# A change to a kernel

A Trainium2 kernel in raw Bass. Each change is traced through the code before it is run; then its result is given, and at the end why.

## The inputs

The reference program's inputs, by name, type and shape:

~~~text
x: float32 [8, 100, 512]
ctx_1024: float32 [8, 722, 512]
mask_Bx1x1xS2_ik0: int32 [8, 1, 1, 722]
g_xattn: float32 [2]
g_ffn: float32 [2]
L0_xattn_Wq: float32 [512, 512]
L0_xattn_Wk: float32 [512, 512]
L0_xattn_Wv: float32 [512, 512]
L0_xattn_Wp: float32 [512, 512]
L0_xattn_bp: float32 [512]
L0_xattn_ln_g: float32 [32]
L0_xattn_ln_b: float32 [32]
L0_ffn_gate_weight: float32 [32, 512]
L0_ffn_e_score_correction_bias: float32 [32]
L0_ffn_experts_gate_up: float32 [32, 512, 512]
L0_ffn_experts_down: float32 [32, 512, 256]
L0_ffn_shared_gate_w: float32 [512, 512]
L0_ffn_shared_up_w: float32 [512, 512]
L0_ffn_shared_down_w: float32 [512, 512]
L1_xattn_Wq: float32 [512, 512]
L1_xattn_bq: float32 [512]
L1_xattn_Wk: float32 [512, 512]
L1_xattn_bk: float32 [512]
L1_xattn_Wv: float32 [512, 512]
L1_xattn_bv: float32 [512]
L1_xattn_Wo: float32 [512, 512]
L1_xattn_bo: float32 [512]
L1_ffn_w_router: float32 [8, 512]
L1_ffn_w_gate: float32 [1024, 512]
L1_ffn_w_down: float32 [8, 512, 1024]
~~~

## The kernel

This version passes the check below. Parts that the changes do not touch are left out, as marked.

~~~python
from contextlib import ExitStack
import concourse.bass as bass
from concourse import mybir
F32 = mybir.dt.float32
F32R = mybir.dt.float32r
I32 = mybir.dt.int32
ALU = mybir.AluOpType
ACT = mybir.ActivationFunctionType
AX = mybir.AxisListType.X
P = 128
B, SQ, SK, D = 8, 100, 722, 512
NT = B * SQ
NK = D // P
H = 16
HD = D // H
GH = P // HD
NG = H // GH
KC = -(-SK // P)
KTAIL = SK - (KC - 1) * P
KHALF = (362, 360)
KOFF = 512 - KHALF[0]
LN_EPS = 1e-5
L0_SCALE = 8.0 / HD
L1_SCALE = float(1.0 / (HD ** 0.5))
# ... lines 25 to 33 left out
PRIMED = 1
def prime(eng, *sems):
    for s in sems:
        eng.sem_inc(s, PRIMED)
class Chain:
    def __init__(self, eng, sem):
        self.eng, self.sem, self.n = eng, sem, 0
    def step(self, ins):
        self.n += 1
        ins.then_inc(self.sem, 1)
        self.eng.wait_ge(self.sem, self.n)
def key_halves():
    return ((0, KHALF[0], KOFF), (KHALF[0], KHALF[1], 512))
def chunk_rows(c):
    return P if c < KC - 1 else KTAIL
def project_context(nc, sem, A, S):
    with ExitStack() as ctx:
        sb = lambda name, shape, dt=F32: ctx.enter_context(nc.sbuf_tensor(name, shape, dt))
        ps = lambda name, shape: ctx.enter_context(nc.psum_tensor(name, shape, F32))
# ... lines 53 to 56 left out
        w_mean = sb("w_mean", [P, NK * H])
        ctx_raw = sb("ctx_raw", [P, NK, SK])
        ctx_hi = [sb(f"ctx_hi{i}", [P, NK, SK], F32R) for i in range(2)]
        ctx_lo = [sb(f"ctx_lo{i}", [P, NK, SK], F32R) for i in range(2)]
        mask_raw = sb("mask_raw", [P, SK], I32)
        keep = sb("keep", [P, SK])
        sq = sb("sq", [P, SK])
        lnv = sb("lnv", [P, SK])
        k0n = sb("k0n", [P, SK])
        k0f = sb("k0f", [P, SK])
        k1f = sb("k1f", [P, SK])
        kst = [[sb(f"kst{L}_{part}", [P, SK], F32R) for part in "hl"] for L in range(2)]
# ... lines 69 to 73 left out
        row = slice(KOFF, KOFF + SK)
# ... lines 75 to 79 left out
        mask_in = sem("pc_mask_in")
# ... lines 81 to 93 left out
        v_order = [(L, c) for L in range(2) for c in range(KC)]
        @block.sync
        def _(sp):
            prime(sp, *k_stored, *v_stored)
# ... lines 98 to 103 left out
            with sp.Fori(0, B // 2) as it:
                for par in range(2):
                    n = it * 2 + par
                    sp.wait_ge(k1f_done, n * NK + PRIMED)
                    sp.dma_start(mask_raw[:], A["mask"][bass.ds(n, 1), :].broadcast_to([P, SK])).then_inc(mask_in, 16)
                    sp.wait_ge(ctx_split, (n + 1) * NK)
                    sp.dma_start(ctx_raw[:], A["ctxT"][n + 1]).then_inc(ctx_in, 16)
                    for m in range(NK):
                        r = n * NK + m
                        for q in (3 * m, 3 * m + 1, 3 * m + 2):
# ... lines 114 to 116 left out
                            sp.dma_start(S["V"][L][n, c * P:c * P + w, :], vst[0:w, q % 2]).then_inc(v_stored[q % 2], 16)
                        for L in range(2):
                            sp.wait_ge(hi_done[L], r + 1 + PRIMED)
                            sp.wait_ge(lo_done[L], r + 1 + PRIMED)
                            for part in range(2):
                                sp.dma_start(S["K"][L][part, m * P:(m + 1) * P, n, :], kst[L][part][:].bitcast(F32)).then_inc(k_stored[L], 16)
            for L in range(2):
                sp.wait_ge(k_stored[L], 2 * 16 * B * NK + PRIMED)
                sp.wait_ge(v_stored[L], 16 * B * KC + PRIMED)
        @block.tensor
        def _(pe):
            prime(pe, v_done)
            def product(out, wt, k, cols, first, last):
                wh, wl, xh, xl = wt
                nc.tensor.matmul(out, wh, xh, start=first, stop=False)
                nc.tensor.matmul(out, wh, xl, start=False, stop=False)
                return nc.tensor.matmul(out, wl, xh, start=False, stop=last)
            def k_chunk(L, m, par, done):
                name = f"k{L}"
                for col, w, at in key_halves():
                    for k in range(NK):
                        ws = slice(m * P, (m + 1) * P)
                        ins = product(psK[L][:, at:at + w],
                                      (w_hi[name][:, k, ws], w_lo[name][:, k, ws],
                                       ctx_hi[par][:, k, col:col + w], ctx_lo[par][:, k, col:col + w]),
# ... lines 142 to 155 left out
            with pe.Fori(0, B // 2) as it:
                for par in range(2):
                    n = it * 2 + par
                    pe.wait_ge(ctx_split, (n + 1) * NK)
                    for m in range(NK):
# ... lines 161 to 166 left out
                        for col, w, at in key_halves():
                            ins = nc.tensor.matmul(psR[:, at:at + w], head_mean[:], sq[:, col:col + w], start=True, stop=True)
# ... lines 169 to 174 left out
        def _(act):
            prime(act, ln_done, *hi_done)
            for i, n in enumerate(w_names):
# ... lines 178 to 181 left out
                nc.scalar.copy(w_hi[n][:], w_raw[:, i % 2]).then_inc(w_hid, 1)
            act.wait_ge(ctx_in, 16)
            for k in range(NK):
                nc.scalar.copy(ctx_hi[0][:, k, :], ctx_raw[:, k, :]).then_inc(ctx_hid, 1)
            with act.Fori(0, B // 2) as it:
                for par in range(2):
# ... lines 188 to 190 left out
                    for m in range(NK):
                        r = n * NK + m
                        act.wait_ge(k0_done, r + 1)
                        nc.scalar.activation(sq[:], psK[0][:, row], ACT.Square).then_inc(sq_done, 1)
                        nc.scalar.copy(ctx_hi[1 - par][:, m, :], ctx_raw[:, m, :]).then_inc(ctx_hid, 1)
                        act.wait_ge(var_done, r + 1)
                        act.wait_ge(k0n_done, r + PRIMED)
                        nc.scalar.activation(lnv[:], psR[:, row], ACT.Ln, bias=S["eps"][:, 0:1]).then_inc(ln_done, 1)
                        act.wait_ge(ln_done, r + 1 + PRIMED)
                        nc.scalar.activation(lnv[:], lnv[:], ACT.Exp, scale=-0.5).then_inc(rstd_done, 1)
                        for L, f_done, kf in ((0, k0f_done, k0f), (1, k1f_done, k1f)):
                            act.wait_ge(f_done, r + 1 + L * PRIMED)
                            act.wait_ge(k_stored[L], 32 * r + PRIMED)
                            nc.scalar.copy(kst[L][0][:], kf[:]).then_inc(hi_done[L], 1)
        @block.gpsimd
        def _(pool):
            prime(pool, *lo_done)
# ... lines 208 to 210 left out
            with pool.Fori(0, B // 2) as it:
# ... lines 212 to 223 left out
        def _(dve):
            prime(dve, k0n_done, k1f_done, *v_copied)
            link = Chain(dve, dch).step
            dve.wait_ge(w_in[0], 16)
            heads = w_raw[:, 0].rearrange("p c (h d) -> p (c h) d", d=HD)
            link(nc.vector.tensor_reduce(w_mean[:], heads, axis=AX, op=ALU.add))
            link(nc.vector.tensor_scalar(w_mean[:], w_mean[:], 1.0 / HD, None, ALU.mult))
            nc.vector.tensor_tensor(heads, heads, w_mean[:].unsqueeze(2).broadcast_to([P, NK * H, HD]), ALU.subtract).then_inc(w_hid, 1)
# ... lines 232 to 234 left out
            with dve.Fori(0, B // 2) as it:
                for par in range(2):
                    n = it * 2 + par
                    dve.wait_ge(mask_in, 16 * (n + 1))
                    nc.vector.tensor_scalar(keep[:], mask_raw[:], 0.0, None, ALU.not_equal).then_inc(keep_done, 1)
                    dve.wait_ge(keep_done, n + 1)
                    for m in range(NK):
# ... lines 242 to 251 left out
                        nc.vector.tensor_tensor(k0n[:], psK[0][:, row], lnv[:], ALU.mult).then_inc(k0n_done, 1)
# ... lines 253 to 255 left out
                        nc.vector.tensor_scalar(k0f[:], k0n[:], S["cols"][:, C_LNG:C_LNG + 1], S["cols"][:, C_LNB:C_LNB + 1],
                                                ALU.mult, ALU.add).then_inc(k0f_done, 1)
                        dve.wait_ge(k1_done, r + 1)
                        dve.wait_ge(lo_done[1], r + PRIMED)
                        nc.vector.scalar_tensor_tensor(k1f[:], psK[1][:, row], S["cols"][:, C_BK + m:C_BK + m + 1], keep[:],
                                                       ALU.add, ALU.mult).then_inc(k1f_done, 1)
                        v_out(3 * m + 2)
def norm_and_transpose(nc, sem, tag, S, T, ps_t):
# ... lines 264 to 268 left out
    def vector(dve, link):
# ... lines 270 to 280 left out
        link(nc.vector.tensor_tensor(t, y, y, ALU.mult))
        link(nc.vector.tensor_tensor(t, t, var, ALU.mult))
        link(nc.vector.tensor_scalar(t, t, -0.5, 1.5, ALU.mult, ALU.add))
        link(nc.vector.tensor_tensor(t, t, y, ALU.mult))
        for b in range(B):
            nc.vector.tensor_scalar(xn[:, b, :], x[:, b, :], mv[:, b, 0:1], t[:, b:b + 1], ALU.subtract, ALU.mult).then_inc(xn_done, 1)
# ... lines 287 to 289 left out
    def scalar(act):
# ... lines 291 to 293 left out
        nc.scalar.activation(rs[:, 2 * B:3 * B], rs[:, B:2 * B], ACT.Exp, scale=-0.5).then_inc(y_done, 1)
        for b in range(0, B, 2):
            act.wait_ge(xt_done, b + 1)
            nc.scalar.copy(xT[:, :, b * SQ:(b + 1) * SQ], ps_t[b % nps][:, 0:NK * SQ].rearrange("p (c t) -> p c t", c=NK)).then_inc(xT_done, 1)
    def tensor(pe):
        for b in range(B):
# ... lines 300 to 302 left out
            for c in range(NK):
                ins = nc.tensor.transpose(ps_t[b % nps][:, c * SQ:(c + 1) * SQ], xn[:, b, c * P:(c + 1) * P], S["ident"][0:SQ, 0:SQ])
# ... lines 305 to 309 left out
def queries(nc, sem, L, A, S):
    HALF = NT // 2
    tag = f"q{L}"
    with ExitStack() as ctx:
        sb = lambda name, shape, dt=F32: ctx.enter_context(nc.sbuf_tensor(f"{tag}_{name}", shape, dt))
        ps = lambda name, shape: ctx.enter_context(nc.psum_tensor(f"{tag}_{name}", shape, F32))
        T = norm_tiles(sb)
        xT = T["xT"]
        wq = sb("wq", [P, NK, D])
        w_mean = sb("w_mean", [P, NK * H])
# ... lines 320 to 333 left out
        steps = [(m, h) for m in range(NK) for h in range(2)]
        @block.sync
        def _(sp):
            sp.dma_start(wq[:], A[f"wT_q{L}"].rearrange("(c p) n -> p c n", p=P)).then_inc(w_in, 16)
            for i, (m, h) in enumerate(steps):
                sp.wait_ge(lo_done, i + 1)
                sp.wait_ge(hi_done, i + 1)
                for part, t in enumerate((q_hi, q_lo)):
                    sp.dma_start(S["Q"][part, m * P:(m + 1) * P, h * HALF:(h + 1) * HALF], t[i % 2][:].bitcast(F32)).then_inc(q_stored[i % 2], 16)
            for i in range(2):
                sp.wait_ge(q_stored[i], 32 * len(steps) // 2)
        @block.tensor
        def _(pe):
            n_tensor(pe)
            pe.wait_ge(xT_done, B)
            pe.wait_ge(w_done, 1)
            def variance(i):
                pe.wait_ge(sq_done, i + 1)
                if i >= 2:
                    pe.wait_ge(ln_done, i - 1)
                nc.tensor.matmul(ps_r[i % 2][:, 0:HALF], S["head_mean"][:], sq[:, i % 2], start=True, stop=True).then_inc(var_done, 1)
            for i, (m, h) in enumerate(steps):
                if i >= 2:
                    pe.wait_ge(qf_done, i - 1)
                for k in range(NK):
                    ins = nc.tensor.matmul(ps_q[i % 2][:, 0:HALF], wq[:, k, m * P:(m + 1) * P],
                                           xT[:, k, h * HALF:(h + 1) * HALF], start=k == 0, stop=k == NK - 1)
                ins.then_inc(q_done, 1)
                if L == 0:
                    variance(i)
        @block.scalar
        def _(act):
            n_scalar(act)
            for i in range(len(steps)):
                if L == 0:
                    act.wait_ge(q_done, i + 1)
                    if i >= 2:
                        act.wait_ge(var_done, i - 1)
                    nc.scalar.activation(sq[:, i % 2], ps_q[i % 2][:, 0:HALF], ACT.Square).then_inc(sq_done, 1)
                    act.wait_ge(var_done, i + 1)
                    if i >= 2:
                        act.wait_ge(qf_done, i - 1)
                    nc.scalar.activation(lnv[:, i % 2], ps_r[i % 2][:, 0:HALF], ACT.Ln, bias=S["eps"][:, 0:1]).then_inc(ln_done, 1)
                    act.wait_ge(ln_done, i + 1)
                    nc.scalar.activation(lnv[:, i % 2], lnv[:, i % 2], ACT.Exp, scale=-0.5).then_inc(rstd_done, 1)
                act.wait_ge(qf_done, i + 1)
                if i >= 2:
                    act.wait_ge(q_stored[i % 2], 32 * (i // 2))
                nc.scalar.copy(q_hi[i % 2][:], qf[:, i % 2]).then_inc(hi_done, 1)
        @block.vector
        def _(dve):
            link = Chain(dve, dch).step
            dve.wait_ge(w_in, 16)
            if L == 0:
                heads = wq[:].rearrange("p c (h d) -> p (c h) d", d=HD)
                link(nc.vector.tensor_reduce(w_mean[:], heads, axis=AX, op=ALU.add))
                link(nc.vector.tensor_scalar(w_mean[:], w_mean[:], 1.0 / HD, None, ALU.mult))
                link(nc.vector.tensor_scalar(gb[:], S["cols"][:, C_LNG:C_LNB + 1], L0_SCALE, None, ALU.mult))
                nc.vector.tensor_tensor(heads, heads, w_mean[:].unsqueeze(2).broadcast_to([P, NK * H, HD]), ALU.subtract).then_inc(w_done, 1)
            else:
                nc.vector.memset(gb[:], 0.0).then_inc(w_done, 1)
            n_vector(dve, link)
            for i, (m, h) in enumerate(steps):
                if i >= 2:
                    dve.wait_ge(hi_done, i - 1)
                    dve.wait_ge(lo_done, i - 1)
                if L == 0:
                    dve.wait_ge(rstd_done, i + 1)
                    link(nc.vector.tensor_tensor(qn[:, i % 2], ps_q[i % 2][:, 0:HALF], lnv[:, i % 2], ALU.mult))
                    nc.vector.tensor_scalar(qf[:, i % 2], qn[:, i % 2], gb[:, 0:1], gb[:, 1:2], ALU.mult, ALU.add).then_inc(qf_done, 1)
                else:
                    dve.wait_ge(q_done, i + 1)
                    nc.vector.tensor_scalar(qf[:, i % 2], ps_q[i % 2][:, 0:HALF], S["cols"][:, C_BQ + m:C_BQ + m + 1], -L1_SCALE,
                                            ALU.add, ALU.mult).then_inc(qf_done, 1)
                dve.wait_ge(hi_done, i + 1)
                if i >= 2:
                    dve.wait_ge(q_stored[i % 2], 32 * (i // 2))
                nc.vector.tensor_tensor(q_lo[i % 2][:], qf[:, i % 2], q_hi[i % 2][:], ALU.subtract).then_inc(lo_done, 1)
def attention(nc, sem, L, A, S):
    tag = f"a{L}"
# ... lines 414 to 428 stand in the diff
        rep = sb("rep", [SQ, P])
        rinvT = sb("rinvT", [P, SQ])
        psS = [ps(f"s{i}", [P, 1024]) for i in range(2)]
# ... lines 432 to 450 stand in the diff
                if L:
# ... lines 452 to 596 stand in the diff
def output(nc, sem, L, A, S):
    tag = f"o{L}"
    with ExitStack() as ctx:
        sb = lambda name, shape, dt=F32: ctx.enter_context(nc.sbuf_tensor(f"{tag}_{name}", shape, dt))
        wo, bias, t = sb("wo", [P, NK, D]), sb("bias", [SQ, D]), sb("t", [SQ, 2, D])
        psY = [ctx.enter_context(nc.psum_tensor(f"{tag}_y{i}", [P, 512], F32)) for i in range(B)]
        w_in, y_done, dch, x_done = sem(tag + "_w_in"), sem(tag + "_y"), sem(tag + "_dch"), sem(tag + "_x")
        block = ctx.enter_context(nc.Block())
        @block.sync
        def _(sp):
            sp.dma_start(wo[:], A[f"wT_o{L}"].rearrange("(c p) n -> p c n", p=P)).then_inc(w_in, 16)
            sp.dma_start(bias[:], A[f"bo{L}"].broadcast_to([SQ, D])).then_inc(w_in, 16)
        @block.tensor
        def _(pe):
            pe.wait_ge(w_in, 32)
            for b in range(B):
                for k in range(NK):
                    ins = nc.tensor.matmul(psY[b][0:SQ, :], S["attnT"][:, k, b * SQ:(b + 1) * SQ], wo[:, k, :], start=k == 0, stop=k == NK - 1)
                ins.then_inc(y_done, 1)
        @block.vector
        def _(dve):
            link = Chain(dve, dch).step
            dve.wait_ge(w_in, 32)
            for b in range(B):
                dve.wait_ge(y_done, b + 1)
                link(nc.vector.tensor_tensor(t[:, b % 2], psY[b][0:SQ, :], bias[:], ALU.add))
                nc.vector.scalar_tensor_tensor(S["x"][:, b, :], t[:, b % 2], S["gates"][0:SQ, L:L + 1], S["x"][:, b, :],
                                               ALU.mult, ALU.add).then_inc(x_done, 1)
            dve.wait_ge(x_done, B)
def top_k(nc, link, vals, n, k, mx, gt, eq, ca, cb, cnt, sel):
    for b in range(B):
        ins = nc.vector.max(mx[:, b, :], vals[:, b, :])
    link(ins)
    thr = mx[:, :, k - 1:k].broadcast_to([SQ, B, n])
    nc.vector.tensor_tensor(gt, vals, thr, ALU.is_gt)
    link(nc.vector.tensor_tensor(eq, vals, thr, ALU.is_equal))
    src, dst, d = eq, ca, 1
    while d < n:
        nc.vector.tensor_copy(dst[:, :, 0:d], src[:, :, 0:d])
        link(nc.vector.tensor_tensor(dst[:, :, d:n], src[:, :, d:n], src[:, :, 0:n - d], ALU.add))
        src, dst, d = dst, (cb if dst is ca else ca), 2 * d
    link(nc.vector.tensor_reduce(cnt, gt, axis=AX, op=ALU.add))
    link(nc.vector.tensor_tensor(dst, src, cnt.unsqueeze(2).broadcast_to([SQ, B, n]), ALU.add))
    link(nc.vector.scalar_tensor_tensor(dst, dst, float(k), eq, ALU.is_le, ALU.mult))
    link(nc.vector.tensor_tensor(sel, dst, gt, ALU.add))
def positions(nc, dve, link, sh, pos, tot, cnt_e, ps_pos, ps_tot):
    view = lambda t: t[0:SQ, 0:B * sh[2]].rearrange("p (b e) -> p b e", b=B)
    link(nc.vector.tensor_copy(pos, view(ps_pos)))
    link(nc.vector.tensor_copy(tot, view(ps_tot)))
    for b in range(1, B):
        link(nc.vector.tensor_tensor(pos[:, b:, :], pos[:, b:, :], tot[:, b - 1:b, :].broadcast_to([SQ, B - b, sh[2]]), ALU.add))
    link(nc.vector.tensor_reduce(cnt_e, tot.rearrange("p b e -> p e b"), axis=AX, op=ALU.add))
def blocks(eng, first, end, step):
    n = end - first
    with eng.Fori(0, n // 2) as it:
        for i in range(2):
            step(it * 2 + (first + i), it + (first + i) // 2, (first + i) % 2)
    if n % 2:
        step(end - 1, (end - 1) // 2, (end - 1) % 2)
def experts(nc, sem, L, A, S, out):
    tag = f"f{L}"
    HALF = NT // 2
    E = (E0, E1)[L]
    NB = (MB0, E1)[L]
    HC = (I0 // P, NI1)[L]
    UB = (1, 2)[L]
    sh = [SQ, B, E]
    with ExitStack() as ctx:
        sb = lambda name, shape, dt=F32: ctx.enter_context(nc.sbuf_tensor(f"{tag}_{name}", shape, dt))
        bank = lambda name: ctx.enter_context(nc.psum_tensor(f"{tag}_{name}", [P, 512], F32))
        T = norm_tiles(sb)
        xT, xn = T["xT"], T["xn"]
        gate_w = sb("gate_w", [P, NK, E])
        sc, gt, eq, ca, cb, sel, pos, tot = (sb(n, sh) for n in ("sc", "gt", "eq", "ca", "cb", "sel", "pos", "tot"))
        mx, cnt = sb("mx", [SQ, B, 8]), sb("cnt", [SQ, B])
        cnt_e, nblk, base, base2 = (sb(n, [SQ, E]) for n in ("cnt_e", "nblk", "base", "base2"))
        block_no, oh, oh2 = sb("block_no", [SQ, NB]), sb("oh", [SQ, NB, E]), sb("oh2", [SQ, NB, E])
        block_at = sb("block_at", [SQ, NB])
        expert_f, expert_i = sb("expert_f", [SQ, NB]), sb("expert_i", [SQ, NB], I32)
        slot_w = sb("slot_w", [SQ, B, 2, E])
# ... lines 677 to 685 left out
        dn_w = [sb(f"dn_w{i}", [P, HC, D]) for i in range(2)]
        sg = sb("sg", [P, I0]) if L == 0 else None
        hid = [sb(f"hid{i}", [P, HC * P]) for i in range(2)]
        hidT = [sb(f"hidT{i}", [P, HC, P]) for i in range(2)]
# ... lines 690 to 704 left out
        logit_done, exp_done, sel_done, pos_done, lm_done, base_done = (sem(f"{tag}_{n}") for n in ("logit", "exp", "sel", "pos", "lm", "base"))
        up_in, dn_in = ([sem(f"{tag}_{n}{i}") for i in range(2)] for n in ("up_in", "dn_in"))
        x_stored, acc_set, zeroed = sem(tag + "_x_stored"), sem(tag + "_acc_set"), sem(tag + "_zeroed")
        picked_done, tok_done, onehot_done = sem(tag + "_picked"), sem(tag + "_tok"), sem(tag + "_onehot")
        ids_done, info_done, row_done, idx_done = (sem(f"{tag}_{n}") for n in ("ids", "info", "row", "idx"))
# ... lines 710 to 722 left out
        def _(sp):
# ... lines 724 to 730 left out
            sp.wait_ge(zeroed, 1)
# ... lines 732 to 738 left out
            def expert(t):
                return sp.value_load(expert_i[0:1, bass.ds(t, 1)], min_val=0, max_val=E0 - 1) if L == 0 else t
# ... lines 741 to 772 left out
        def _(pe):
# ... lines 774 to 781 left out
            if L == 0:
                pe.wait_ge(sh_in, 32)
                for u, (j, h) in enumerate(sh_units):
                    if u >= 2:
                        pe.wait_ge(shg_out, u - 1)
                    for which, banks, done in ((0, psU, sg_done), (1, psH, su_done)):
                        for k in range(NK):
                            at = which * 2 * I0 + j * P
                            ins = nc.tensor.matmul(banks[u % 2][:, 0:HALF], sh_up[:, k, at:at + P], xT[:, k, h * HALF:(h + 1) * HALF],
# ... lines 791 to 812 left out
            def x_transpose(t, c, i):
                pe.wait_ge(gathered[i], (c + 1) * 16)
                pe.wait_ge(xT_out, t + PRIMED)
                for k in range(NK):
                    ins = nc.tensor.transpose(psX[:, k * P:(k + 1) * P], xg[i][:, k * P:(k + 1) * P], S["ident"][:])
# ... lines 818 to 828 left out
            def h_transpose(t, c, i):
                pe.wait_ge((h_done, silu_done)[L], t + 1 + PRIMED)
                pe.wait_ge(hT_out, t + PRIMED)
                for j in range(HC):
                    ins = nc.tensor.transpose(psH[j // 4][:, j % 4 * P:(j % 4 + 1) * P], hid[i][:, j * P:(j + 1) * P], S["ident"][:])
                ins.then_inc(htr_done, 1)
            def down(t, c, i):
# ... lines 836 to 838 left out
                for j in range(HC):
                    ins = nc.tensor.matmul(psY[:], hidT[i][:, j, :], dn_w[i][:, j, :], start=j == 0, stop=j == HC - 1)
                ins.then_inc(dn_done, 1)
            def step(t, c, i, first=False, ids_too=True, x_too=True):
# ... lines 843 to 845 left out
                if not first:
# ... lines 847 to 855 left out
            step(0, 0, 0, first=True)
# ... lines 857 to 861 left out
        def _(act):
            prime(act, xT_out, hT_out, silu_done)
            n_scalar(act)
            act.wait_ge((logit_done, lm_done)[L], 1)
            if L == 0:
                nc.scalar.activation(sc[:], ps8[0:SQ, 0:B * E0].rearrange("p (b e) -> p b e", b=B), ACT.Exp, scale=-1.0).then_inc(exp_done, 1)
                for u, (j, h) in enumerate(sh_units):
# ... lines 869 to 873 left out
                    nc.scalar.copy(sh_u[:, u % 2], psH[u % 2][:, 0:HALF]).then_inc(shg_out, 1)
                for b in range(B):
                    act.wait_ge(shy_done, b + 1)
                    nc.scalar.copy(acc[:, b, :], psU[b % 2][0:SQ, :]).then_inc(shy_out, 1)
            else:
                nc.scalar.activation(sc[:], sc[:], ACT.Exp).then_inc(exp_done, 1)
            def x_out(t, c, i):
                act.wait_ge(xtr_done, t + 1)
                nc.scalar.copy(xgT[i][:].rearrange("p c t -> p (c t)"), psX[:]).then_inc(xT_out, 1)
            def step(t, c, i, x_too=True):
# ... lines 884 to 894 left out
                if L == 0:
                    nc.scalar.copy(hT, psH[0][:, 0:HC * P]).then_inc(hT_out, 1)
                else:
                    nc.scalar.copy(hT[:, 0:512], psH[0][:]).then_inc(hT_half, 1)
                    nc.scalar.copy(hT[:, 512:1024], psH[1][:]).then_inc(hT_out, 1)
# ... lines 900 to 903 left out
        def _(pool):
            prime(pool, added, waited)
            nc.gpsimd.memset(zero[:], 0.0).then_inc(zeroed, 1)
            if L == 0:
                for u, (j, h) in enumerate(sh_units):
                    pool.wait_ge(shg_out, u + 1)
                    pool.wait_ge(lm_done, u + 1)
                    nc.gpsimd.tensor_tensor(sh_h[:, j, h * HALF:(h + 1) * HALF], sh_g[:, u % 2], sh_u[:, u % 2], ALU.mult).then_inc(sh_done, 1)
            pool.wait_ge(x_stored, 32)
            pool.wait_ge(acc_set, 16 * (B + 1))
            def gather(t, c, i):
# ... lines 915 to 919 left out
                nc.gpsimd.indirect_dma_start(xg[i][:], None, x_rows[:, :], bass.IndirectOffsetOnAxis(ap=g_row[i][:, 0:1], axis=0))\
                    .then_inc(gathered[i], 16)
            def scatter(t, c, i):
# ... lines 923 to 927 left out
                nc.gpsimd.indirect_dma_start(acc_rows[:, :], bass.IndirectOffsetOnAxis(ap=s_row[i][:, 0:1], axis=0), yw[i][:], None,
# ... lines 929 to 940 left out
        def _(dve):
            prime(dve, info_done, yw_done, h_done)
# ... lines 943 to 945 left out
            nc.vector.tensor_scalar(block_at[:], block_no[:], float(P), None, ALU.mult)
# ... lines 947 to 950 left out
            if L == 0:
                dve.wait_ge(exp_done, 1)
# ... lines 953 to 961 left out
                link(nc.vector.tensor_tensor(by_group, by_group, gsel[:].rearrange("p b g -> p (b g)").unsqueeze(2)
                                             .broadcast_to([SQ, B * GRP0, gs]), ALU.mult))
                top_k(nc, link, sfc[:], E0, TOP0, mx, gt[:], eq[:], ca[:], cb[:], cnt[:], sel[:])
            else:
# ... lines 966 to 969 left out
                dve.wait_ge(exp_done, 1)
                link(nc.vector.tensor_reduce(cnt[:], sc[:], axis=AX, op=ALU.add))
                link(nc.vector.reciprocal(cnt[:], cnt[:]))
                link(nc.vector.tensor_tensor(sc[:], sc[:], cnt[:].unsqueeze(2).broadcast_to(sh), ALU.mult))
# ... lines 974 to 977 left out
            if L:
                link(nc.vector.scalar_tensor_tensor(sel[:], pos[:], float(CAP1), sel[:], ALU.is_le, ALU.mult))
            weight = slot_w[:, :, 1, :]
            link(nc.vector.tensor_tensor(sc[:], sel[:], sc[:], ALU.mult))
# ... lines 982 to 984 left out
            if L == 0:
                link(nc.vector.tensor_scalar(cnt[:], cnt[:], W0_SCALE, None, ALU.mult))
            link(nc.vector.tensor_tensor(weight, sc[:], cnt[:].unsqueeze(2).broadcast_to(sh), ALU.mult))
            ones_b = lambda t: t.unsqueeze(1).broadcast_to([SQ, NB, E])
            bno = block_no[:].unsqueeze(2).broadcast_to([SQ, NB, E])
            if L == 0:
# ... lines 991 to 993 left out
                src, dst, d = nblk, base, 1
                while d < E:
                    nc.vector.tensor_copy(dst[:, 0:d], src[:, 0:d])
                    link(nc.vector.tensor_tensor(dst[:, d:], src[:, d:], src[:, 0:E - d], ALU.add))
                    src, dst, d = dst, (base2 if dst is base else base), 2 * d
                first = dst
                link(nc.vector.tensor_tensor(oh2[:], bno, ones_b(src[:]), ALU.is_ge))
                link(nc.vector.tensor_tensor(first[:], src[:], nblk[:], ALU.subtract))
                link(nc.vector.tensor_tensor(oh[:], bno, ones_b(first[:]), ALU.is_ge))
                link(nc.vector.tensor_tensor(oh[:], oh[:], oh2[:], ALU.subtract))
                link(nc.vector.tensor_tensor(oh2[:], oh[:], ones_b(S["iota"][0:SQ, 0:E]), ALU.mult))
                link(nc.vector.tensor_reduce(expert_f[:], oh2[:], axis=AX, op=ALU.add))
                nc.vector.tensor_copy(expert_i[:], expert_f[:]).then_inc(base_done, 1)
            else:
                first = base
                link(nc.vector.tensor_copy(first[:], S["iota"][0:SQ, 0:E]))
                link(nc.vector.tensor_tensor(oh[:], bno, ones_b(first[:]), ALU.is_equal))
            link(nc.vector.scalar_tensor_tensor(pos[:], first[:].unsqueeze(1).broadcast_to(sh), float(P), pos[:], ALU.mult, ALU.add))
            link(nc.vector.tensor_tensor(slot_w[:, :, 0, :], pos[:], sel[:], ALU.mult))
            def slots(t, c, i):
                nc.vector.tensor_tensor(picked[:], slot_w[:].rearrange("p b s e -> p (b s) e"),
                                        oh[:, bass.ds(t, 1), :].broadcast_to([SQ, B * 2, E]), ALU.mult).then_inc(picked_done, 1)
# ... lines 1016 to 1019 left out
                nc.vector.scalar_tensor_tensor(onehot[i][:], S["iota1"][0:SQ, :].unsqueeze(1).broadcast_to([SQ, B, P]),
                                               block_at[:, bass.ds(t, 1)], tok[i][:, :, 0:1].broadcast_to([SQ, B, P]),
                                               ALU.add, ALU.is_equal).then_inc(onehot_done, 1)
            def rows(t, c, i):
                dve.wait_ge(ids_done, t + 1)
                nc.vector.tensor_copy(info[:, bass.ds(t, 1), :], psI[:, 0:3].unsqueeze(1)).then_inc(info_done, 1)
                dve.wait_ge(info_done, t + 1 + PRIMED)
                nc.vector.scalar_tensor_tensor(row_f[:], info[:, bass.ds(t, 1), 2], S["spare"][:, 1:2], info[:, bass.ds(t, 1), 1],
                                               ALU.mult, ALU.add).then_inc(row_done, 1)
                dve.wait_ge(row_done, t + 1)
                nc.vector.tensor_scalar(row_i[:, bass.ds(t, 1)], row_f[:], S["spare"][:, 0:1], None, ALU.add)
                nc.vector.tensor_scalar(g_row[i][:], row_f[:], S["spare"][:, 0:1], None, ALU.add).then_inc(idx_done, 1)
            def hidden(t, c, i):
                dve.wait_ge(silu_done, t + 1 + PRIMED)
                nc.vector.tensor_tensor(hid[i][:], sg[:], psU[0][:, I0:2 * I0], ALU.mult).then_inc(h_done, 1)
            def weighted(t, c, i):
                dve.wait_ge(dn_done, t + 1)
                dve.wait_ge(added, t + PRIMED)
                nc.vector.tensor_copy(s_row[i][:], row_i[:, bass.ds(t, 1)])
                nc.vector.tensor_scalar(yw[i][:], psY[:], info[:, bass.ds(t, 1), 0], None, ALU.mult).then_inc(yw_done, 1)
            def step(t, c, i, first=False, rows_too=True, slots_too=True):
                if L == 0:
                    hidden(t, c, i)
                if rows_too:
                    rows(t + 2, c + 1, i)
                if not first:
# ... lines 1046 to 1049 left out
            rows(0, 0, 0)
            slots(1, 0, 1)
            rows(1, 0, 1)
            slots(2, 1, 0)
            step(0, 0, 0, first=True)
# ... lines 1055 to 1059 left out
            for b in range(B):
                nc.vector.scalar_tensor_tensor(S["x"][:, b, :], acc[:, b, :], S["gates"][0:SQ, 2 + L:3 + L], S["x"][:, b, :],
                                               ALU.mult, ALU.add).then_inc(x_done, 1)
            dve.wait_ge(x_done, B)
def setup(nc, sem, A, S):
    x_in, c_in, g_done = sem("st_x_in"), sem("st_c_in"), sem("st_g")
    z_done, c_done, i_done = sem("st_z"), sem("st_c"), sem("st_i")
    with (nc.sbuf_tensor("iota_i", [P, 2, P], I32) as iota_i, nc.sbuf_tensor("token_i", [P, B], I32) as token_i,
# ... lines 1068 to 1079 left out
        def _(dve):
            nc.vector.memset(S["eps"][:], LN_EPS).then_inc(z_done, 1)
            nc.vector.memset(S["ident"][:], 0.0).then_inc(z_done, 1)
# ... lines 1083 to 1086 left out
            for j in range(GH):
                nc.vector.memset(S["head_mean"][j * HD:(j + 1) * HD, j * HD:(j + 1) * HD], 1.0 / HD).then_inc(c_done, 1)
        @block.gpsimd
        def _(pool):
            pool.wait_ge(z_done, 4)
            nc.gpsimd.affine_select(out=S["ident"][:], in_=S["ident"][:], compare_op=ALU.not_equal, fill=1.0, base=0,
# ... lines 1093 to 1105 left out
            nc.gpsimd.tensor_scalar(S["spare"][:, 1:2], S["spare"][:, 0:1], -1.0, 0.0, ALU.mult, ALU.add).then_inc(c_done, 1)
            pool.wait_ge(c_done, 6 + GH)
def build(nc, A, out):
    with ExitStack() as ctx:
        sb = lambda name, shape, dt=F32: ctx.enter_context(nc.sbuf_tensor(name, shape, dt))
        layer_sems = []
        def sem(name):
            layer_sems.append(nc.alloc_semaphore(name=name))
            return layer_sems[-1]
        dram = lambda name, shape, dt: nc.dram_tensor(name, shape, dt, kind="Internal").ap()
        S = {
            "x": sb("x_sb", [SQ, B, D]), "cols": sb("cols_sb", [P, NCOLS]), "gates": sb("gates", [P, 4]),
            "ident": sb("ident", [P, P]), "head_mean": sb("head_mean", [P, P]), "eps": sb("eps", [P, 1]),
            "ones": sb("ones", [SQ, SQ]), "upto": sb("upto", [SQ, SQ]), "attnT": sb("attnT", [P, NK, NT]),
            "K": [dram(f"scr_k{L}", [2, D, B, SK], F32) for L in range(2)],
            "V": [dram(f"scr_v{L}", [B, SK, D], F32) for L in range(2)],
            "Q": dram("scr_q", [2, D, NT], F32),
# ... lines 1123 to 1127 left out
        for L in range(2):
# ... lines 1129 to 1136 left out
def lay_out(i):
# ... lines 1138 to 1140 left out
    ctxT = i["ctx_1024"].reshape(B, SK, NK, P).transpose(0, 3, 2, 1)
    a["ctxT"] = np.concatenate([ctxT, np.zeros((1, P, NK, SK), ctxT.dtype)])
    a["x"] = i["x"]
    a["mask"] = i["mask_Bx1x1xS2_ik0"].reshape(B, SK)
    for L in range(2):
# ... lines 1146 to 1149 left out
    col = lambda v: v.reshape(NK, P).T
    a["cols"] = np.concatenate([np.tile(i["L0_xattn_ln_g"], GH)[:, None], np.tile(i["L0_xattn_ln_b"], GH)[:, None],
                                col(i["L1_xattn_bk"]), col(i["L1_xattn_bq"]), col(i["L1_xattn_bv"]),
# ... lines 1153 to 1173 left out
~~~

## The check

Each version is built for the chip and then run in the instruction-level simulator with its race detector on. The run must end, and the outputs must be finite and agree with the reference within bounds. A version can fail by a data race, a semaphore race, a deadlock, NaN or inf, wrong values, a read of memory that it has not written, or a refusal by the build. The simulator fills memory that was never written with NaN and refuses most reads of bytes that still belong to an earlier tile. The race detector takes semaphore waits and drains, with what follows from them, as order. Queue order serves between TensorE's matmuls and transposes, except in the row-tile case below; on another engine it does not order a compute instruction's write after an earlier compute instruction's read, whatever the distance. It also counts as data races, when nothing orders them, two engines on one PSUM bank and 32-partition quadrant, reads included; two matmuls from different row tiles of one tiling mode into one bank and quadrant; and two Pool instructions in which different Q7 cores both read or both write the same 16 partitions, the cores being counted from each operand's start partition. A wait on an engine's compute instruction covers its earlier compute instructions. Most reads of SBUF or PSUM bytes last written under another tensor's name are refused, padding included.

## Change 1, to the kernel above

~~~diff
--- before.py
+++ after.py
@@ -414,15 +414,15 @@
     with ExitStack() as ctx:
         sb = lambda name, shape, dt=F32: ctx.enter_context(nc.sbuf_tensor(f"{tag}_{name}", shape, dt))
         ps = lambda name, shape: ctx.enter_context(nc.psum_tensor(f"{tag}_{name}", shape, F32))
-        k_st = [sb(f"k_st{i}", [P, GH, SK], F32R) for i in range(2)]
-        q_st = [sb(f"q_st{i}", [P, GH, SQ], F32R) for i in range(2)]
-        v_sb = [sb(f"v{i}", [P, KC, P]) for i in range(2)]
+        k_st = [sb(f"k_st{i}", [P, GH, SK], F32R) for i in range(NG)]
+        q_st = [sb(f"q_st{i}", [P, GH, SQ], F32R) for i in range(NG)]
+        v_sb = [sb(f"v{i}", [P, KC, P]) for i in range(NG)]
         prob = [sb(f"prob{i}", [SQ, KC * P]) for i in range(2)]
         probT = [sb(f"probT{i}", [P, KC * SQ]) for i in range(2)]
-        scored = [sb(f"scored{i}", [SQ, SK]) for i in range(2)] if L else None
+        scored = [sb(f"scored{i}", [SQ, SK]) for i in range(4)] if L else None
         mask_raw = sb("mask_raw", [SQ, SK], I32) if L else None
         masked = sb("masked", [SQ, SK]) if L else None
-        nmax = sb("nmax", [SQ, 2])
+        nmax = sb("nmax", [SQ, 4])
         wait_here = sb("wait_here", [SQ, 2])
         rsum = sb("rsum", [SQ, 2, GH])
         rinv = sb("rinv", [SQ, GH])
@@ -432,19 +432,24 @@
         psT = [ps(f"t{i}", [P, 512]) for i in range(2)]
         psO = [ps(f"o{i}", [P, 512]) for i in range(2)]
         row = slice(KOFF, KOFF + SK)
-        HC = KC // 2 * SQ
-        loaded = [sem(f"{tag}_loaded{i}") for i in range(2)]
+        CV = 2
+        loaded = [sem(f"{tag}_loaded{i}") for i in range(NG)]
         mask_in, mask_done = sem(tag + "_mask_in"), sem(tag + "_mask_done")
         zeroed = sem(tag + "_zeroed")
         s_done, max_done, exp_done, t_done = sem(tag + "_s"), sem(tag + "_max"), sem(tag + "_exp"), sem(tag + "_t")
-        ta_out, tb_out = sem(tag + "_ta"), sem(tag + "_tb")
+        tv_out, ts_out = sem(tag + "_tv"), sem(tag + "_ts")
         pv_done, rinv_done, rep_done = sem(tag + "_pv"), sem(tag + "_rinv"), sem(tag + "_rep")
-        rt_done = [sem(f"{tag}_rt{i}") for i in range(2)]
+        rt_done = [sem(f"{tag}_rt{i}") for i in range(NG)]
         rinvT_done = sem(tag + "_rinvT")
-        normed = [sem(f"{tag}_normed{i}") for i in range(2)]
+        normed = sem(tag + "_normed")
         bv_done = sem(tag + "_bv")
         block = ctx.enter_context(nc.Block())
         LOADS = 8 + 2
+        def bodies(eng, body):
+            body(0, first=True)
+            with eng.Fori(1, B - 1) as b:
+                body(b)
+            body(B - 1, last=True)
         @block.sync
         def _(sp):
             with sp.Fori(0, B) as b:
@@ -452,145 +457,158 @@
                     sp.wait_ge(mask_done, b + PRIMED)
                     sp.dma_start(mask_raw[:], A["mask"][bass.ds(b, 1), :].broadcast_to([SQ, SK])).then_inc(mask_in, 16)
                 for g in range(NG):
-                    i = g % 2
-                    sp.wait_ge(rt_done[i], b * 2 + g // 2 + PRIMED)
+                    sp.wait_ge(rt_done[g], b + PRIMED)
                     for quad, (qp, kp) in enumerate(((0, 0), (0, 1), (1, 0), (1, 1))):
                         rows = slice(quad * HD, (quad + 1) * HD)
-                        sp.dma_start(q_st[i][rows].bitcast(F32), S["Q"][qp, g * P:(g + 1) * P, bass.ds(b * SQ, SQ)]
-                                     .rearrange("(h d) t -> d h t", d=HD)).then_inc(loaded[i], 16)
-                        sp.dma_start(k_st[i][rows].bitcast(F32), S["K"][L][kp, g * P:(g + 1) * P, b, :]
-                                     .rearrange("(h d) t -> d h t", d=HD)).then_inc(loaded[i], 16)
-                    sp.dma_start(v_sb[i][:, 0:KC - 1, :], S["V"][L][b, 0:(KC - 1) * P, g * P:(g + 1) * P]
-                                 .rearrange("(c p) d -> p c d", p=P)).then_inc(loaded[i], 16)
-                    sp.dma_start(v_sb[i][0:KTAIL, KC - 1, :], S["V"][L][b, (KC - 1) * P:SK, g * P:(g + 1) * P]).then_inc(loaded[i], 16)
+                        sp.dma_start(q_st[g][rows].bitcast(F32), S["Q"][qp, g * P:(g + 1) * P, bass.ds(b * SQ, SQ)]
+                                     .rearrange("(h d) t -> d h t", d=HD)).then_inc(loaded[g], 16)
+                        sp.dma_start(k_st[g][rows].bitcast(F32), S["K"][L][kp, g * P:(g + 1) * P, b, :]
+                                     .rearrange("(h d) t -> d h t", d=HD)).then_inc(loaded[g], 16)
+                    sp.dma_start(v_sb[g][:, 0:KC - 1, :], S["V"][L][b, 0:(KC - 1) * P, g * P:(g + 1) * P]
+                                 .rearrange("(c p) d -> p c d", p=P)).then_inc(loaded[g], 16)
+                    sp.dma_start(v_sb[g][0:KTAIL, KC - 1, :], S["V"][L][b, (KC - 1) * P:SK, g * P:(g + 1) * P]).then_inc(loaded[g], 16)
         @block.tensor
         def _(pe):
             prime(pe, *rt_done)
-            with pe.Fori(0, B) as b:
-                n0 = b * H
+            def body(b, first=False, last=False):
                 def scores(i):
-                    g = i // GH
+                    n, g = b * H + i, i % H // GH
                     if i % GH == 0:
-                        pe.wait_ge(loaded[g % 2], (b * 2 + g // 2 + 1) * 16 * LOADS)
-                    if i >= 2:
-                        pe.wait_ge(max_done if L else exp_done, n0 + (i - 1))
+                        pe.wait_ge(loaded[g], (b + i // H + 1) * 16 * LOADS)
+                    if not (first and i < 2):
+                        pe.wait_ge(max_done if L else exp_done, n - 1)
                     for col, w, at in key_halves():
-                        ins = nc.tensor.matmul(psS[i % 2][0:SQ, at:at + w], q_st[g % 2][:, i % GH, :],
-                                               k_st[g % 2][:, i % GH, col:col + w], start=True, stop=True)
+                        ins = nc.tensor.matmul(psS[i % 2][0:SQ, at:at + w], q_st[g][:, i % GH, :],
+                                               k_st[g][:, i % GH, col:col + w], start=True, stop=True)
                     ins.then_inc(s_done, 1)
                 def transposes(i):
-                    pe.wait_ge(exp_done, n0 + (i + 1))
-                    pe.wait_ge(ta_out, n0 + i + PRIMED)
-                    pe.wait_ge(tb_out, n0 + i + PRIMED)
+                    n = b * H + i
+                    pe.wait_ge(exp_done, n + 1)
+                    pe.wait_ge(tv_out, n + PRIMED)
+                    pe.wait_ge(ts_out, n + PRIMED)
                     for c in range(KC):
-                        at = c % (KC // 2) * SQ
-                        ins = nc.tensor.transpose(psT[c // (KC // 2)][:, at:at + SQ], prob[i % 2][:, c * P:(c + 1) * P],
-                                                  S["ident"][0:SQ, 0:SQ])
+                        half, at = (0, c * SQ) if c < CV else (1, (c - CV) * SQ)
+                        ins = nc.tensor.transpose(psT[half][:, at:at + SQ], prob[i % 2][:, c * P:(c + 1) * P], S["ident"][0:SQ, 0:SQ])
                     ins.then_inc(t_done, 1)
                 def values(i):
-                    g, j = divmod(i, GH)
-                    pe.wait_ge(ta_out, n0 + (i + 1) + PRIMED)
-                    pe.wait_ge(tb_out, n0 + (i + 1) + PRIMED)
-                    if j == 0:
-                        pe.wait_ge(normed[g % 2], b * 2 + g // 2 + PRIMED)
+                    n, g, j = b * H + i, i % H // GH, i % GH
+                    pe.wait_ge(tv_out, n + 1 + PRIMED)
+                    pe.wait_ge(ts_out, n + 1 + PRIMED)
+                    if j == 0 and not (first and g < 2):
+                        pe.wait_ge(normed, b * NG + (i // GH - 1))
                     for c in range(KC):
                         w = chunk_rows(c)
-                        ins = nc.tensor.matmul(psO[g % 2][j * HD:(j + 1) * HD, 0:SQ], v_sb[g % 2][0:w, c, j * HD:(j + 1) * HD],
+                        ins = nc.tensor.matmul(psO[g % 2][j * HD:(j + 1) * HD, 0:SQ], v_sb[g][0:w, c, j * HD:(j + 1) * HD],
                                                probT[i % 2][0:w, c * SQ:(c + 1) * SQ], start=c == 0, stop=c == KC - 1)
                     ins.then_inc(pv_done, 1)
-                    if j == GH - 1:
-                        pe.wait_ge(rep_done, b * NG + (g + 1))
-                        nc.tensor.transpose(psO[g % 2][:, P:P + SQ], rep[:], S["ident"][0:SQ, 0:SQ]).then_inc(rt_done[g % 2], 1)
-                pe.wait_ge(zeroed, 2)
-                scores(0)
+                def sums_transpose(g):
+                    pe.wait_ge(rep_done, b * NG + (g + 1))
+                    nc.tensor.transpose(psO[g % 2][:, P:P + SQ], rep[:], S["ident"][0:SQ, 0:SQ]).then_inc(rt_done[g % NG], 1)
+                if first:
+                    scores(0)
+                    scores(1)
                 for i in range(H):
-                    if i + 1 < H:
-                        scores(i + 1)
+                    if not (last and i + 2 >= H):
+                        scores(i + 2)
                     transposes(i)
-                    if i:
+                    if not (first and i == 0):
                         values(i - 1)
-                values(H - 1)
+                    if i % GH == 1 and not (first and i == 1):
+                        sums_transpose(i // GH - 1)
+                if last:
+                    values(H - 1)
+                    sums_transpose(NG - 1)
+            pe.wait_ge(zeroed, 2)
+            bodies(pe, body)
         @block.scalar
         def _(act):
-            prime(act, tb_out)
-            with act.Fori(0, B) as b:
-                n0 = b * H
-                def second_half(i):
-                    act.wait_ge(t_done, n0 + (i + 1))
-                    if i >= 2:
-                        act.wait_ge(pv_done, n0 + (i - 1))
-                    nc.scalar.copy(probT[i % 2][:, HC:], psT[1][:, 0:HC]).then_inc(tb_out, 1)
+            prime(act, ts_out)
+            def body(b, first=False, last=False):
+                def second_part(i):
+                    n = b * H + i
+                    act.wait_ge(t_done, n + 1)
+                    if not (first and i < 2):
+                        act.wait_ge(pv_done, n - 1)
+                    nc.scalar.copy(probT[i % 2][:, CV * SQ:], psT[1][:, 0:(KC - CV) * SQ]).then_inc(ts_out, 1)
                 for i in range(H):
-                    g = i // GH
-                    act.wait_ge(max_done, n0 + (i + 1))
-                    if i >= 2:
-                        act.wait_ge(t_done, n0 + (i - 1))
-                    if g >= 2 and i % GH == 0:
+                    n, g = b * H + i, i // GH
+                    act.wait_ge(max_done, n + 1)
+                    if not (first and i < 2):
+                        act.wait_ge(t_done, n - 1)
+                    if i % GH == 0 and not (first and g < 2):
                         act.wait_ge(rinv_done, b * NG + (g - 1))
-                    if L:
-                        nc.scalar.activation(prob[i % 2][:, 0:SK], scored[i % 2][:], ACT.Exp, bias=nmax[:, i % 2:i % 2 + 1], scale=-1.0,
-                                             accum_out=rsum[:, g % 2, i % GH:i % GH + 1]).then_inc(exp_done, 1)
-                    else:
-                        nc.scalar.activation(prob[i % 2][:, 0:SK], psS[i % 2][0:SQ, row], ACT.Exp, bias=nmax[:, i % 2:i % 2 + 1],
-                                             accum_out=rsum[:, g % 2, i % GH:i % GH + 1]).then_inc(exp_done, 1)
-                    if i:
-                        second_half(i - 1)
-                second_half(H - 1)
+                    src = scored[i % 4][:] if L else psS[i % 2][0:SQ, row]
+                    nc.scalar.activation(prob[i % 2][:, 0:SK], src, ACT.Exp, bias=nmax[:, i % 4:i % 4 + 1], scale=-1.0 if L else 1.0,
+                                         accum_out=rsum[:, g % 2, i % GH:i % GH + 1]).then_inc(exp_done, 1)
+                    if not (first and i == 0):
+                        second_part(i - 1)
+                if last:
+                    second_part(H - 1)
+            bodies(act, body)
         @block.vector
         def _(dve):
-            prime(dve, mask_done, ta_out, *normed)
+            prime(dve, mask_done, tv_out)
             for t in prob:
                 nc.vector.memset(t[:, SK:], 0.0).then_inc(zeroed, 1)
-            with dve.Fori(0, B) as b:
-                n0 = b * H
-                if L:
-                    dve.wait_ge(mask_in, (b + 1) * 16)
+            def body(b, first=False, last=False):
+                def mask(after):
+                    dve.wait_ge(mask_in, (b + after + 1) * 16)
+                    if after:
+                        dve.wait_ge(max_done, b * H + H)
                     nc.vector.tensor_scalar(masked[:], mask_raw[:], 0.0, NEG, ALU.is_equal, ALU.mult).then_inc(mask_done, 1)
-                    dve.wait_ge(mask_done, b + 1 + PRIMED)
+                    dve.wait_ge(mask_done, b + (after + 1 + PRIMED))
                 def row_max(i):
-                    dve.wait_ge(s_done, n0 + (i + 1))
-                    if i >= 2:
-                        dve.wait_ge(exp_done, n0 + (i - 1))
-                    out = nmax[:, i % 2:i % 2 + 1]
+                    n = b * H + i
+                    dve.wait_ge(s_done, n + 1)
+                    if not (first and i < 4):
+                        dve.wait_ge(exp_done, n - 3)
+                    out = nmax[:, i % 4:i % 4 + 1]
                     if L:
                         nc.vector.memset(wait_here[:, i % 2:i % 2 + 1], 0.0)
-                        nc.vector.tensor_tensor_reduce(out=scored[i % 2][:], in0=psS[i % 2][0:SQ, row], in1=masked[:], scale=1.0,
+                        nc.vector.tensor_tensor_reduce(out=scored[i % 4][:], in0=psS[i % 2][0:SQ, row], in1=masked[:], scale=1.0,
                                                        scalar=3.0e38, op0=ALU.add, op1=ALU.min, accum_out=out).then_inc(max_done, 1)
                     else:
                         nc.vector.tensor_reduce(out, psS[i % 2][0:SQ, row], axis=AX, op=ALU.max, negate=True).then_inc(max_done, 1)
-                def first_half(i):
-                    dve.wait_ge(t_done, n0 + (i + 1))
-                    if i >= 2:
-                        dve.wait_ge(pv_done, n0 + (i - 1))
-                    nc.vector.tensor_copy(probT[i % 2][:, 0:HC], psT[0][:, 0:HC]).then_inc(ta_out, 1)
+                def first_part(i):
+                    n = b * H + i
+                    dve.wait_ge(t_done, n + 1)
+                    if not (first and i < 2):
+                        dve.wait_ge(pv_done, n - 1)
+                    nc.vector.tensor_copy(probT[i % 2][:, 0:CV * SQ], psT[0][:, 0:CV * SQ]).then_inc(tv_out, 1)
                 def reciprocal_sums(g):
                     G = b * NG + g
-                    dve.wait_ge(exp_done, n0 + (g + 1) * GH)
+                    dve.wait_ge(exp_done, b * H + (g + 1) * GH)
                     nc.vector.reciprocal(rinv[:], rsum[:, g % 2, :]).then_inc(rinv_done, 1)
                     dve.wait_ge(rinv_done, G + 1)
                     nc.vector.tensor_copy(rep[:].rearrange("p (h d) -> p h d", h=GH),
                                           rinv[:].unsqueeze(2).broadcast_to([SQ, GH, HD])).then_inc(rep_done, 1)
                 def normalise(g):
                     G = b * NG + g
-                    dve.wait_ge(rt_done[g % 2], b * 2 + (g // 2 + 1) + PRIMED)
+                    dve.wait_ge(rt_done[g % NG], b + (g // NG + 1 + PRIMED))
                     nc.vector.tensor_copy(rinvT[:], psO[g % 2][:, P:P + SQ]).then_inc(rinvT_done, 1)
                     dve.wait_ge(rinvT_done, G + 1)
-                    nc.vector.tensor_tensor(S["attnT"][:, g, bass.ds(b * SQ, SQ)], psO[g % 2][:, 0:SQ], rinvT[:], ALU.mult)\
-                        .then_inc(normed[g % 2], 1)
+                    out = S["attnT"][:, g % NG, bass.ds(b * SQ + g // NG * SQ, SQ)]
+                    nc.vector.tensor_tensor(out, psO[g % 2][:, 0:SQ], rinvT[:], ALU.mult).then_inc(normed, 1)
+                if first:
+                    if L:
+                        mask(0)
+                    row_max(0)
+                    row_max(1)
                 for i in range(H):
-                    row_max(i)
-                    if i:
-                        first_half(i - 1)
-                    if i and i % GH == 0:
-                        reciprocal_sums(i // GH - 1)
-                    if i > GH and i % GH == 2:
+                    if not (last and i + 2 >= H):
+                        if L and i + 2 == H:
+                            mask(1)
+                        row_max(i + 2)
+                    first_part(i)
+                    if i % GH == GH - 1:
+                        reciprocal_sums(i // GH)
+                    if i % GH == 2 and not (first and i == 2):
                         normalise(i // GH - 1)
-                first_half(H - 1)
-                reciprocal_sums(NG - 1)
-                normalise(NG - 1)
+                if last:
+                    normalise(NG - 1)
+            bodies(dve, body)
             if L:
-                for i in range(2):
-                    dve.wait_ge(normed[i], B * NG // 2 + PRIMED)
+                dve.wait_ge(normed, B * NG)
                 for k in range(NK):
                     nc.vector.tensor_scalar(S["attnT"][:, k, :], S["attnT"][:, k, :], S["cols"][:, C_BV + k:C_BV + k + 1], None, ALU.add)\
                         .then_inc(bv_done, 1)
~~~

### Trace

1. Hunks in order.
 - Buffers: `k_st`, `q_st`, `v_sb` go from 2 to `NG` = 4; `scored` from 2 to 4; `nmax` from 2 to 4 columns.
 - Semaphores: `loaded`, `rt_done` become 4; `normed` becomes one, unprimed; `ta_out`/`tb_out` become `tv_out`/`ts_out`; the transpose split is `CV = 2`, not 3. `bodies` runs batch 0, a loop over 1..6, then batch 7.
 - Sync: waits on `rt_done[g]` at `b + PRIMED`.
 - PE: scores two heads ahead across batches; `values` one behind; `sums_transpose` moved to `i % GH == 1` of the next group.
 - ACT: `second_part` one behind across batches.
 - DVE: `mask`, `row_max` two ahead, `first_part` in step, `reciprocal_sums` at `i % 4 == 3`, `normalise` at `i % 4 == 2`.

2. Space. `k_st` is 4·11552 = 46208 bytes, `q_st` 6400, `v_sb` 12288, `prob` 6144, `probT` 4800, `scored` 11552, masks 5776, the rest about 1 KiB: near 94 KB. Persistent `x` (16384), `attnT` (12800) and small tiles add some 35 KB. The Trainium skill gives about 208 KiB usable, so there is wide room. PSUM is still 4 + 2 + 2 banks. `psT[1]` now holds (6−2)·100 = 400 fp32, within 512; `psT[0]` holds 200.

3. Loads. Does a reload of slot g overtake a reader? For batch 1 the sync engine waits `rt_done[g]` ≥ 2: prime 1 plus batch 0's `sums_transpose(g)`. On PE that transpose follows all `scores` and `values` of the group, and matmuls complete in program order. `scores(16)` in body b takes g = 0 and waits `loaded[0]` ≥ (b+2)·160; each batch adds 10·16. The next 160 cannot begin before PE has passed the earlier wait, so the wait is met only by the intended increments.

4. Index wrap. With `i = -1`: `n = 16b−1`, `g = 15//4 = 3`, `j = 3`, `probT[1]`; head 15 uses the same. `sums_transpose(-1)`: `psO[1]`, `rt_done[3]`, `rep_done` ≥ 4b. `normalise(-1)`: `rt_done[3]` ≥ b + 1, which is prime plus b transposes; output at column `b*100 − 100`, never below 0 because `first` skips it. All agree with group 3 of the previous batch.

5. `psS`. `scores(n)` waits count n−1, so head n−2 is consumed. For L = 0 that is `exp_done`, whose exp itself waited `max_done`, so the DVE and ACT reads of a bank are ordered too. For L = 1 only DVE reads `psS`. `nmax` and `scored` slot n % 4: `row_max(n)` waits `exp_done` ≥ n−3, so exp of head n−4 is done; H is a multiple of 4, so `row_max(16)` takes slot 0 as the next body's exp does.

6. `wait_here` has still 2 columns while `row_max` now waits only for exp n−4. Is memset n ordered after memset n−2? `s_done` ≥ n+1 comes from `scores(n)`, which for L = 1 waited `max_done` ≥ n−1, the reduce of head n−2; a wait on it covers the memset before it. Closed.

7. `prob`, `psT`, `probT`. Exp n waits `t_done` ≥ n−1 (transposes n−2). Transposes n wait both copies of n−1. Copies of n wait `pv_done` ≥ n−1 (values n−2). DVE writes columns 0:200, ACT 200:600; the six transposes place chunks 0–1 in `psT[0]` and 2–5 in `psT[1]`, one reading engine each. The `prob` tail is zeroed and PE waits `zeroed` 2 once, before everything.

8. `psO`. `values` of group G, j = 0, waits `normed` ≥ G−1, so group G−2 is normalised. `sums_transpose(g)` runs after the first head of g+1 has gone to the other bank. DVE reads bank g % 2 only after `rt_done`, and PE does not return to it until `normed`. No bank is shared in time.

9. Single buffers `rep`, `rinv`, `rinvT`. DVE order does not order a write after an earlier read, so a wait is needed.
 - `rep`/`rinv`: `reciprocal_sums(g+1)` at step 4g+7 follows `normalise(g)` at 4g+6, which waited `rt_done`, thus PE's read of `rep`, thus the copy that read `rinv`.
 - `rinvT`: `normalise(G+1)` writes it after `normalise(G)` read it. Between them stands `dve.wait_ge(rinv_done, G + 1)` inside the next `reciprocal_sums`; that reciprocal is issued after the multiply and the wait on it covers the multiply. In the last body `normalise(2)` is at i = 14, `reciprocal_sums(3)` at 15, `normalise(3)` after: the same cover.
 - `rsum`: exp of group G waits `rinv_done` ≥ G−1, i.e. the reciprocal of G−2.

10. Mask, L = 1. Body b, i = 14: `mask(1)` waits `mask_in` ≥ 16(b+2) and `max_done` ≥ 16b+16, all readers of `masked` through head 15 (`row_max(15)` was at i = 13). It then waits `mask_done` ≥ b+3: prime plus b+2 masks. Body 7 has no call. The sync engine reaches mask b+1 after issuing group 3 of batch b, needing `rt_done[3]` from PE step 1 of body b, well before step 14, and `mask_done` ≥ b+2, which the earlier mask gave. No cycle.

11. Deadlock, steady step n. PE: scores n+2 (exp n for L = 0, max n for L = 1), transposes n (exp n, copies n−1), values n−1 (copies n−1). ACT: exp n (max n, transposes n−2), second part n−1 (transposes n−1, values n−3). DVE: max n+2 (scores n+2, exp n−2), first part n (transposes n, values n−2). Exp n needs max n, which DVE did at step n−2; transposes n need ACT's second part n−1, which follows exp n and needs transposes n−1. But PE step n−1 has those done. At n = 4k+1 `sums_transpose` needs `rep` from DVE step 4k−1; at 4k+2 DVE needs that transpose, whose values n−2 need ACT step n−1. Everything points backward. First trip: `scores(0)` and `scores(1)` have no wait, then `scores(2)` waits count 1. Last trip: scores and maxima stop at head 15, and values 15, sums 3 and normalise 3 drain.

12. Values. `scale` is 1.0 for L = 0 and −1.0 for L = 1, matching before. Head counts reach 128, and `normed` reaches 32 = `B * NG` before the `bv` add. Operands keep their engines and memories: ACT and DVE on PSUM, SBUF targets.

13. Subtractions on the loop value (`n - 3`, `b * NG - 1`) stay non-negative for b ≥ 1; whether the expression class takes them is not printed and nothing shows against it.

14. No fault was found. The riskiest new access is the reuse of single-buffered `rinvT` and of the 2-column `wait_here` under longer lookahead; `dve.wait_ge(rinv_done, G + 1)` and `pe.wait_ge(max_done if L else exp_done, n - 1)` close them. The forecast is a pass, the remaining doubt lying in builder handling of the expressions.

Verdict before the run: it passes the check (chance of passing: 88 in 100).

### Result

The version passed the check.

## Why change 1 passed

A near version failed with a data race:

~~~text
RaceCondition: Single-core race (core 0)
WRITE(a1_masked) without proper synchronization with prior op READ(a1_masked) which is DVE instruction #1631, but this WRITE is only synchronized with DVE instructions through #1629.
Prior Instruction I-7721 : DVE TENSOR_TENSOR_REDUCE_ADD_MIN out=[dt.float32@a1_scored3_set:[[722, 100], [1, 722]], dt.float32@a1_nmax_set+3:[[4, 100], [1, 1]]] in=[dt.float32@a1_s1_set+150:[[1024, 100], [1, 722]], dt.float32@a1_masked_set:[[722, 100], [1, 722]], 300000000000000000000000000000000000000, 1] isa_opcode=174 verify=True op_name=TENSOR_TENSOR_REDUCE_ADD_MIN rd1_en=True subdim=0 shape=CustomDveShape.TTSS imm2=0.0 row=1 perf_max=0 stateful=False 
[cut]
~~~

From that version to this one:

~~~diff
--- before.py
+++ after.py
@@ -554,4 +554,6 @@
                 def mask(after):
                     dve.wait_ge(mask_in, (b + after + 1) * 16)
+                    if after:
+                        dve.wait_ge(max_done, b * H + H)
                     nc.vector.tensor_scalar(masked[:], mask_raw[:], 0.0, NEG, ALU.is_equal, ALU.mult).then_inc(mask_done, 1)
                     dve.wait_ge(mask_done, b + (after + 1 + PRIMED))
~~~

The tightest spot is the rewrite of the single buffer `masked`. In body b, `row_max(15)` is issued at i = 13 and `mask(1)` at i = 14, both on the vector engine. Only `first_part(13)` stands between them, and its waits on `t_done` and `pv_done` rest on heads 13 and 11, so they do not cover head 15's maximum.

The deciding rule is the check's: on an engine other than TensorE, queue order does not order a write after an earlier read. The line that orders it is `dve.wait_ge(max_done, b * H + H)`. After `row_max(15)` the count is 16b + 16, so the wait covers every reader of `masked`.

The near version differs only by that wait and its `if after:`. Its message names a write of `a1_masked` ordered only through DVE #1629 against a read in #1631. That reader writes `a1_scored3_set` and `a1_nmax_set+3`, slot 3, likely head 15.

In the kernel before the change, the mask was written at the top of the loop, after `reciprocal_sums(NG - 1)`. Its wait on `rinv_done` follows `row_max(15)` and covers it.

On a chip. No chip run of this version is shown, and a pass in the simulator leaves that open.

The trace in hindsight. The forecast was right. Step 10 decided it: it puts `row_max(15)` at i = 13, `mask(1)` at i = 14, and closes the reuse with `max_done` ≥ 16b+16, the very wait the near version lacks. Step 14, however, names `rinvT` and `wait_here` as riskiest and passes over `masked`. Recounted and matching: the 93168 bytes behind step 2's estimate, `normed` at 32, `mask_done` ≥ b+3, and the step 9 schedule of 4g+6 against 4g+7. One clause is false: step 11 says that `scores(0)` and `scores(1)` have no wait, but `scores(0)` waits on `loaded[0]`, after PE's wait on `zeroed`; the primed `rt_done` lets that load start, so no deadlock follows. Step 13 left open whether the builder takes the subtractions on the loop value; this build and run settle that it does.

To carry over. When a change moves a rewrite of a single-buffered tile closer to its last reader on the same vector engine, list the waits between the two and check that one covers that last reader, not an earlier head.
